# A change to a kernel

A Trainium2 kernel in Tile. Each change is traced through the code before it is run; then its result is given, and at the end why.

## The inputs

From the reference program:

~~~python
kernel_name = 'mk_adaln_attn_ffn_d1_seqx_r4_ac83b5'
~~~

The reference program's inputs, by name, type and shape:

~~~text
x: float32 [2, 1024, 256]
cond_8: float32 [2, 8]
L0_cond_W_base: float32 [256, 256]
L0_cond_b_base: float32 [256]
L0_cond_As: float32 [8, 16, 256]
L0_cond_Bs: float32 [8, 256, 16]
L0_attn_in_proj_w: float32 [1024, 256]
L0_attn_out_proj_w: float32 [256, 512]
L0_attn_conv_w_f: float32 [512, 4]
L0_attn_conv_b_f: float32 [512]
L0_attn_x_proj_w_f: float32 [48, 512]
L0_attn_dt_proj_w_f: float32 [512, 16]
L0_attn_dt_proj_b_f: float32 [512]
L0_attn_A_log_f: float32 [512, 16]
L0_attn_D_f: float32 [512]
L0_attn_conv_w_r: float32 [512, 4]
L0_attn_conv_b_r: float32 [512]
L0_attn_x_proj_w_r: float32 [48, 512]
L0_attn_dt_proj_w_r: float32 [512, 16]
L0_attn_dt_proj_b_r: float32 [512]
L0_attn_A_log_r: float32 [512, 16]
L0_attn_D_r: float32 [512]
L0_cond2_weight: float32 [8, 256, 256]
L0_cond2_mask: float32 [256, 256]
L0_cond2_bias: float32 [256]
L0_ffn_Wg: float32 [256, 8]
L0_ffn_bg: float32 [8]
L0_ffn_W1: float32 [8, 256, 1024]
L0_ffn_W2: float32 [8, 1024, 256]
L0_ffn_W3: float32 [8, 256, 1024]
~~~

## The kernel

This version passes the check below. Parts that the changes do not touch are left out, as marked.

~~~python
from contextlib import ExitStack
from functools import partial
import concourse.bass as bass
import concourse.tile as tile
from concourse import mybir
from concourse.bass import ds, ts
from concourse.masks import make_identity, make_upper_triangular
from concourse._compat import with_exitstack
F32 = mybir.dt.float32
BF16 = mybir.dt.bfloat16
I32 = mybir.dt.int32
AF = mybir.ActivationFunctionType
ALU = mybir.AluOpType
AX = mybir.AxisListType
PSUM = bass.MemoryType.PSUM
P = 128
B, L, DM = 2, 1024, 256
NT = B * L
DI, NS, DTR, DC = 512, 16, 16, 4
NE, HF = 8, 1024
TC = 512
KD = DM // P
KI = DI // P
KH = HF // P
NCH = L // TC
PADX = DC - 1
QW = 32
NI = P // QW
NG = NS // NI
NQ = DI // QW
LORA_SCALE = 2.0
NTC = NT // TC
NTT = NT // P
NBLK = 2 * NTT + NE - 1
FIRST = 8
WBUFS = 3
ROW_B, ROW_C, ROW_DT, XROWS = 0, 32, 64, 80
# ... lines 38 to 61 left out
):
    nc = tc.nc
    const = ctx.enter_context(tc.tile_pool(name="const", bufs=1))
    ident = const.tile([P, P], F32, name="ident")
    make_identity(nc, ident)
    xT = const.tile([P, KD, NT], F32, name="xT")
    xT_src = xT_in.rearrange("(k p) t -> p k t", p=P)
    wbotT = const.tile([P, B, KD, DM], F32, name="wbotT")
    c2_bias_sb = const.tile([P, KD], F32, name="c2_bias_sb")
    moe_dram = ctx.enter_context(tc.tile_pool(name="moe_dram", bufs=1, space=bass.MemoryType.DRAM))
    yrows = moe_dram.tile([NT + P, DM], F32, name="yrows")
    xrows = moe_dram.tile([NT + P, DM], F32, name="xrows")
    xrows0 = moe_dram.tile([L, DM], F32, name="xrows0")
    in_eff = const.tile([P, B, KD, 2 * DI], F32, name="in_eff")
    xp = const.tile([P, KI, L + 2 * PADX], F32, name="xp")
    wg_sb = const.tile([P, KD, NE], F32, name="wg_sb")
    bg_sb = const.tile([P, NE], F32, name="bg_sb")
    logits = const.tile([P, NTT, NE], F32, name="logits")
    consumed = const.tile([P, NE], F32, name="consumed")
    eid = const.tile([P, WBUFS + NBLK], F32, name="eid")
    ctl = const.tile([P, 2, NBLK], I32, name="ctl")
    pair = ctx.enter_context(tc.tile_pool(name="pair", bufs=2))
    small = ctx.enter_context(tc.tile_pool(name="small", bufs=2))
    mamba = ExitStack()
    dram = mamba.enter_context(tc.tile_pool(name="dram", bufs=2, space=bass.MemoryType.DRAM))
    mconst = mamba.enter_context(tc.tile_pool(name="mconst", bufs=1))
    in_bias = mconst.tile([P, 2 * KI], F32, name="in_bias")
    dirs = []
    for tag, (conv_w, conv_b, xprojT, dtprojT, dt_b, a_log, d_skip) in (("f", dir_f), ("r", dir_r)):
        dirs.append(
            dict(
                conv_w=mconst.tile([P, KI, DC], F32, name=f"conv_w_{tag}"),
                conv_b=mconst.tile([P, KI], F32, name=f"conv_b_{tag}"),
                xprojT=mconst.tile([P, KI, XROWS], F32, name=f"xprojT_{tag}"),
                dtprojT=mconst.tile([XROWS, DI], F32, name=f"dtprojT_{tag}"),
                dt_b=mconst.tile([P, KI], F32, name=f"dt_b_{tag}"),
                a=mconst.tile([P, NQ, NG], F32, name=f"a_{tag}"),
                d=mconst.tile([P, KI], F32, name=f"d_{tag}"),
                ddiag=mconst.tile([P, KI, P], F32, name=f"ddiag_{tag}"),
# ... lines 101 to 115 left out
    def ready_dir(rev):
        w = dirs[rev]
        nc.scalar.activation(w["a"], w["a"], AF.Exp)
        nc.gpsimd.tensor_scalar(w["a"], w["a"], -1.0, None, ALU.mult)
        for d in range(KI):
            nc.gpsimd.tensor_scalar(w["ddiag"][:, d, :], ident, w["d"][:, d : d + 1], None, ALU.mult)
    cdiag = mconst.tile([P, KI, DC, P], F32, name="cdiag")
    def conv_diagonals(rev, d):
        for k in range(DC):
            nc.gpsimd.tensor_scalar(
                cdiag[:, d, k, :], ident, dirs[rev]["conv_w"][:, d, k : k + 1], None, ALU.mult
            )
    with (
        tc.tile_pool(name="fold_sb", bufs=1) as fsb,
        tc.tile_pool(name="c2", bufs=1) as c2,
        tc.tile_pool(name="fold_ps", bufs=2, space=PSUM) as fps,
    ):
        w_baseT_sb = fsb.tile([P, KD, DM], F32, name="w_baseT_sb")
        asT_sb = fsb.tile([P, KD, P], F32, name="asT_sb")
        bsT_sb = fsb.tile([P, DM], F32, name="bsT_sb")
        crow_sb = fsb.tile([P, B], F32, name="crow_sb")
        b_base_sb = fsb.tile([P, KD], F32, name="b_base_sb")
        in_projT_sb = fsb.tile([P, KD, 2 * DI], F32, name="in_projT_sb")
# ... lines 139 to 152 left out
        as_ps = fps.tile([P, DM], F32, tag="w", name="as_ps")
        for k in range(KD):
            nc.tensor.transpose(as_ps[:, ts(k, P)], asT_sb[:, k, :], ident)
        as_sb = fsb.tile([P, DM], F32, name="as_sb")
        nc.vector.tensor_copy(as_sb, as_ps)
        bsT_w = fsb.tile([P, B, DM], F32, name="bsT_w")
        w_eff = fsb.tile([P, B, KD, DM], F32, name="w_eff")
        def effective(b):
# ... lines 161 to 163 left out
            for m in range(KD):
                pw = fps.tile([P, DM], F32, tag="w", name=f"pw_{b}_{m}")
# ... lines 166 to 174 left out
        def effective_in(b, n):
            for k in range(KD):
                pe = fps.tile([P, DI], F32, tag="e", name=f"pe_{b}_{k}_{n}")
                for m in range(KD):
                    nc.tensor.matmul(
                        pe,
                        w_eff[:, b, m, ts(k, P)],
                        in_projT_sb[:, m, ts(n, DI)],
                        start=(m == 0),
                        stop=(m == KD - 1),
                    )
                nc.vector.tensor_copy(in_eff[:, b, k, ts(n, DI)], pe)
        def bias_in(n):
            pib = fps.tile([P, KI], F32, tag="w", name=f"pib_{n}")
            for m in range(KI):
                for k in range(KD):
                    nc.tensor.matmul(
                        pib[:, m : m + 1],
                        in_projT_sb[:, k, ds(n * DI + m * P, P)],
                        b_base_sb[:, k : k + 1],
                        start=(k == 0),
                        stop=(k == KD - 1),
                    )
            nc.vector.tensor_copy(in_bias[:, ts(n, KI)], pib)
# ... lines 199 to 207 left out
        c2_w_sb = c2.tile([P, NE, KD, DM], F32, name="c2_w_sb")
        c2_m_sb = c2.tile([P, KD, DM], F32, name="c2_m_sb")
        y_sb = c2.tile([P, B * NE], F32, name="y_sb")
# ... lines 211 to 228 left out
    out_projT_sb = mconst.tile([P, KI, DM], F32, name="out_projT_sb")
# ... lines 230 to 240 left out
    fold = mconst.tile([P, QW], F32, name="fold")
# ... lines 242 to 245 left out
    hpool = mamba.enter_context(tc.tile_pool(name="hpool", bufs=4, **own))
    ring = mamba.enter_context(tc.tile_pool(name="ring", bufs=3, **own))
    ps_b = mamba.enter_context(tc.tile_pool(name="ps_b", bufs=1, space=PSUM, **own))
    ps_a = mamba.enter_context(tc.tile_pool(name="ps_a", bufs=2, space=PSUM, **own))
    ps_y = mamba.enter_context(tc.tile_pool(name="ps_y", bufs=1, space=PSUM, **own))
    ps_m = mamba.enter_context(tc.tile_pool(name="ps_m", bufs=1, space=PSUM, **own))
# ... lines 252 to 258 left out
    def bank(name):
        turn_no[0] += 1
        if starting and turn_no[0] % 3:
            return ps_a.tile([P, TC], F32, tag="da", name=name)
        return ps_m.tile([P, TC], F32, tag="mm", name=name)
    nc.gpsimd.memset(xp[:, :, 0:PADX], 0.0)
    nc.gpsimd.memset(xp[:, :, PADX + L : L + 2 * PADX], 0.0)
    def project(ps, b, m, cols):
        for k in range(KD):
            nc.tensor.matmul(
                ps, in_eff[:, b, k, ts(m, P)], xT[:, k, cols], start=(k == 0), stop=(k == KD - 1)
            )
    def step(product, act=(), hold=1, vector=(), pool=(), then=()):
        return dict(
            product=product,
            act=list(act),
            hold=hold,
            vector=list(vector),
            pool=list(pool),
            then=list(then),
        )
    def step_in(b, c, m):
        box = {}
        def product():
            box["ps"] = bank(f"px_{b}_{c}_{m}")
            project(box["ps"], b, m, ds(b * L + c * TC, TC))
        def evict():
            nc.scalar.activation(
                xp[:, m, ds(PADX + c * TC, TC)],
                box["ps"],
                AF.Identity,
                bias=in_bias[:, m : m + 1],
            )
        return step(product, [evict])
    szs = {}
    def step_gate(i, m):
        b, rev, c = order[i]
        box = {}
        def product():
            if m == 0:
                szs[i] = pair.tile([P, KI, TC], F32, tag="sz", name=f"sz_{i}")
            box["ps"] = bank(f"pz_{i}_{m}")
            project(box["ps"], b, KI + m, ds(b * L + c * TC, TC))
        def evict():
            nc.scalar.activation(
                szs[i][:, m, :], box["ps"], AF.Identity, bias=in_bias[:, KI + m : KI + m + 1]
            )
        return step(product, [evict])
    blocks = {}
    def steps_prepare(i):
        b, rev, c = order[i]
        w = dirs[rev]
        nm = f"{b}_{rev}_{c}"
        blk = blocks[i] = {}
        blk["xc"] = xc = pair.tile([P, KI, TC], F32, tag="xc", name=f"xc_{nm}")
        out = []
        def conv(d):
            box = {}
            def product():
                box["ps"] = bank(f"pcv_{nm}_{d}")
                for k in range(DC):
                    off = c * TC + (2 * PADX - k if rev else k)
                    nc.tensor.matmul(
                        box["ps"],
                        cdiag[:, d, k, :],
                        xp[:, d, ds(off, TC)],
                        start=(k == 0),
                        stop=(k == DC - 1),
                    )
            def evict():
                done = nc.scalar.activation(
                    xc[:, d, :],
                    box["ps"],
                    AF.Silu if starting else AF.Identity,
                    bias=w["conv_b"][:, d : d + 1],
                )
                if starting and d == KI - 1:
                    exp_and_log_after(done)
            return step(product, [evict])
        def exp_and_log_after(done):
            with tc.issue_after(done.ins):
                nc.scalar.preload_act_table_set("natural_log_exp_and_others")
        def silu(v, tag):
            box = {}
            def act1():
                box["e"] = small.tile([P, TC], F32, tag=tag, name=f"silu_{tag}_{nm}")
                nc.scalar.activation(box["e"], v, AF.Exp, scale=-1.0)
            def act2():
                nc.scalar.activation(box["e"], box["e"], AF.Ln, bias=1.0)
            def act3():
                nc.scalar.activation(box["e"], box["e"], AF.Exp, scale=-1.0)
            def multiply():
                nc.gpsimd.tensor_tensor(v, v, box["e"], ALU.mult)
                blk["silus"] = blk.get("silus", 0) + 1
            return [act1, act2, act3], multiply
        def also(st, acts, multiply):
            st.setdefault("also", []).append(step(None, acts, pool=[multiply]))
        def x_proj():
            box = {}
            def product():
                assert starting or blk["silus"] >= (KI + 2 if rev else KI)
                box["ps"] = bank(f"pd_{nm}")
                for k in range(KI):
                    nc.tensor.matmul(
                        box["ps"][0:XROWS, :],
                        w["xprojT"][:, k, :],
                        xc[:, k, :],
                        start=(k == 0),
                        stop=(k == KI - 1),
                    )
            def evict():
                blk["xdbl"] = small.tile([XROWS, TC], F32, tag="xdbl", name=f"xdbl_{nm}")
                nc.scalar.copy(blk["xdbl"], box["ps"][0:XROWS, :])
            def write_c():
                blk["crow"] = dram.tile([NI, NG * TC], F32, tag="crow", name=f"crow_{nm}")
                nc.sync.dma_start(
                    blk["crow"].rearrange("i (s t) -> (i s) t", s=NG),
                    blk["xdbl"][ROW_C : ROW_C + NS, :],
                )
            def read_c(s):
                if s == 0:
                    blk["c4"] = pair.tile([P, NG, TC], F32, tag="c4", name=f"c4_{nm}")
                nc.sync.dma_start(
                    blk["c4"][:, s, :],
                    blk["crow"][:, ts(s, TC)].unsqueeze(1).to_broadcast([NI, QW, TC]),
                )
            reads = [partial(read_c, s) for s in range(NG)]
            return step(product, [evict], then=[write_c, None, *reads])
        def delta(d):
            box = {}
            def product():
                box["ps"] = bank(f"pt_{nm}_{d}")
                nc.tensor.matmul(
                    box["ps"],
                    w["dtprojT"][ROW_DT : ROW_DT + DTR, ts(d, P)],
                    blk["xdbl"][ROW_DT : ROW_DT + DTR, :],
                    start=True,
                    stop=True,
                )
                if d == 0:
                    blk["rows"] = dram.tile([2, DI, TC], F32, tag="rows", name=f"rows_{nm}")
            def tile_(tag):
                box[tag] = small.tile([P, TC], F32, tag=tag, name=f"{tag}_{nm}_{d}")
                return box[tag]
            bias = w["dt_b"][:, d : d + 1]
            adder = nc.vector if starting and d < 2 else nc.gpsimd
            def evict1():
                nc.scalar.activation(tile_("dt"), box["ps"], AF.Relu, bias=bias)
            def evict2():
                nc.scalar.activation(tile_("ev"), box["ps"], AF.Abs, bias=bias)
            def act1():
                nc.scalar.activation(box["ev"], box["ev"], AF.Exp, scale=-1.0)
            def act2():
                nc.scalar.activation(tile_("u"), box["ev"], AF.Identity, bias=1.0)
            def act3():
                nc.scalar.activation(tile_("av"), box["u"], AF.Ln)
            def act4():
                nc.scalar.activation(box["u"], box["u"], AF.Identity, bias=-1.0)
            def add1():
                adder.tensor_tensor(box["ev"], box["ev"], box["u"], ALU.subtract)
            def add2():
                adder.tensor_tensor(box["av"], box["av"], box["ev"], ALU.add)
            def add3():
                adder.tensor_tensor(box["dt"], box["dt"], box["av"], ALU.add)
            def add4():
                adder.tensor_tensor(box["u"], box["dt"], xc[:, d, :], ALU.mult)
            def write1():
                nc.sync.dma_start(blk["rows"][0, ts(d, P), :], box["dt"])
            def write2():
                blk["wrote"] = nc.sync.dma_start(blk["rows"][1, ts(d, P), :], box["u"])
                blk["written"] = d + 1
# ... lines 430 to 437 left out
        if not starting:
            tags = ("ev", "u", "av", "dt")
            for d, tag in enumerate(tags):
                acts, multiply = silu(xc[:, d, :], tag)
                out[d]["act"] += acts
                out[d]["pool"].append(multiply)
                if rev and d in (1, 2):
                    also(out[d], *silu(szs[i][:, d - 1, :], tags[d - 1]))
            out[-1]["hold"] = len(out[-1]["act"])
        if i + 1 < nblk and order[i + 1][1] != rev:
            out[-1]["pool"] += [partial(conv_diagonals, 1 - rev, d) for d in range(KI)]
        out.append(x_proj())
        if rev:
            for d in (2, 3):
# ... lines 452 to 457 left out
        def product():
            assert (i, KI - 1) in taken
            box["ps"] = bank(f"po_{i}_{m}")
            for k in range(KI):
                nc.tensor.matmul(
                    box["ps"],
                    out_projT_sb[:, k, ts(m, P)],
                    ysums[c][:, k, :],
                    start=(k == 0),
                    stop=(k == KI - 1),
                )
        def evict():
            x_m = xT[:, m, ds(b * L + c * TC, TC)]
            nc.vector.tensor_tensor(x_m, x_m, box["ps"], ALU.add)
        return step(product, hold=0, vector=[evict])
    taken = set()
    states, ysums, hbs, spreads, das, quads = {}, {}, {}, {}, {}, {}
    def broadcast_b(i):
        b4 = blocks[i]["b4"] = ps_b.tile([P, NG, TC], F32, tag="b4", name=f"b4_{i}")
        for s in range(NG):
            nc.tensor.matmul(
                b4[:, s, :],
                sel[:, s].rearrange("n i c -> n (i c)"),
                blocks[i]["xdbl"][ROW_B : ROW_B + NS, :],
                start=True,
                stop=True,
            )
    def spread(j):
        i, g = divmod(j, NQ)
        rows = blocks[i]["rows"]
        assert blocks[i].get("written", 0) > g // NI, (i, g)
        out = []
        for w, tag in enumerate(("dt4", "dtx4")):
            t = ring.tile([P, TC], F32, tag=tag, name=f"{tag}_{j}")
            nc.sync.dma_start(
                t, rows[w, ts(g, QW), :].unsqueeze(0).to_broadcast([NI, QW, TC])
            )
            out.append(t)
        spreads[j] = out
    def decay(j, s):
        if j >= total:
            return
        i, g = divmod(j, NQ)
        da = das[j, s] = ps_a.tile([P, TC], F32, tag="da", name=f"da_{j}_{s}")
        a = dirs[order[i][1]]["a"]
        nc.scalar.activation(da, spreads[j][0], AF.Exp, scale=a[:, g, s : s + 1])
    def inject(j):
        i, g = divmod(j, NQ)
        b, rev, c = order[i]
        if i % NCH == 0 and g == 0:
            states[b, rev] = small.tile([P, NQ, NG], F32, tag="state", name=f"state_{i}")
        hb = hbs[j] = hpool.tile([P, NG, TC], F32, tag="hb", name=f"hb_{j}")
        nc.vector.tensor_tensor(
            hb,
            spreads[j][1].unsqueeze(1).to_broadcast([P, NG, TC]),
            blocks[i]["b4"],
            ALU.mult,
        )
    def scan(j, s):
        i, g = divmod(j, NQ)
        b, rev, c = order[i]
        turned = -1 if rev else 1
        h_s = hbs[j][:, s, ::turned]
        nc.vector.tensor_tensor_scan(
            h_s,
            das.pop((j, s))[:, ::turned],
            h_s,
            0.0 if i % NCH == 0 else states[b, rev][:, g, s : s + 1],
            ALU.mult,
            ALU.add,
        )
    def readout(j):
        i, g = divmod(j, NQ)
        b, rev, c = order[i]
        hb = hbs[j]
        if i % NCH != NCH - 1:
            nc.gpsimd.tensor_copy(states[b, rev][:, g, :], hb[:, :, 0 if rev else TC - 1])
        if j + 1 < total:
            nc.gpsimd.tensor_tensor(hb, hb, blocks[i]["c4"], ALU.mult)
            return
        for s in range(NG):
            eng = nc.vector if s == NG - 1 else nc.gpsimd
            eng.tensor_tensor(hb[:, s, :], hb[:, s, :], blocks[i]["c4"][:, s, :], ALU.mult)
    def add_states(group):
        i, g = divmod(group[0], NQ)
        b, rev, c = order[i]
        d = g // NI
        w, xc = dirs[rev], blocks[i]["xc"]
        if g % NI == 0:
            yp = quads[i] = ps_y.tile([P, TC], F32, tag="yp", name=f"yp_{i}_{d}")
            nc.tensor.matmul(
                yp, w["ddiag"][:, d, :], xc[:, d, :], start=True, stop=False, skip_group_check=True
            )
            if rev:
                nc.tensor.matmul(
                    yp, ident, ysums[c][:, d, :], start=False, stop=False, skip_group_check=True
                )
        yp = quads[i]
        for s in range(NG):
            for j in group:
                q = j % NI
                nc.tensor.matmul(
                    yp[ts(q, QW), :],
                    fold,
                    hbs[j][:, s, :],
                    start=False,
                    stop=(s == NG - 1),
                    tile_position=(0, q * QW),
                    skip_group_check=True,
# ... lines 567 to 569 left out
    def take(i, d):
        b, rev, c = order[i]
        if not rev and d == 0:
            ysums[c] = pair.tile([P, KI, TC], F32, tag="ysum", name=f"ysum_{i}")
        yp, ysum = quads[i], ysums[c]
        taken.add((i, d))
        if rev:
            nc.vector.tensor_tensor(ysum[:, d, :], szs[i][:, d, :], yp, ALU.mult)
        else:
            nc.scalar.copy(ysum[:, d, :], yp)
    outs, b_left = {}, []
    def last_out(m, ks):
        if m not in outs:
            if m == 0:
                outs[m] = ps_m.tile([P, TC], F32, tag="mm", name="po_last_0")
            else:
                b_left.append(ps_b.tile([P, NG, TC], F32, tag="b4", name="b_left"))
                outs[m] = b_left[0][:, NG - 1, :]
        for k in ks:
            nc.tensor.matmul(
                outs[m],
                out_projT_sb[:, k, ts(m, P)],
                ysums[order[-1][2]][:, k, :],
                start=(k == 0),
                stop=(k == KI - 1),
            )
    XT = in_eff[:, 0, :, 0:TC]
    xr = in_eff[:, 0, :, TC : 2 * TC].rearrange("p h (q m) -> p h q m", m=DM)
    NQC = TC // P
    NT0 = L // P
    def rows_product(px, t, m):
        for k in range(KD):
            nc.tensor.matmul(
                px,
                wbotT[:, t * TC // L, k, ts(m, P)],
                xT[:, k, ts(t, TC)],
                start=(k == 0),
                stop=(k == KD - 1),
            )
    def rows_evict(px, m):
        nc.scalar.activation(XT[:, m, :], px, AF.Identity, bias=c2_bias_sb[:, m : m + 1])
    def rows_sum(t, m):
        acc = xT[:, m, ts(t, TC)]
        nc.gpsimd.tensor_tensor(acc, acc, XT[:, m, :], ALU.add)
    def logits_product(plog):
        for q in range(NQC):
            for k in range(KD):
                nc.tensor.matmul(
                    plog[:, q, :],
                    XT[:, k, ts(q, P)],
                    wg_sb[:, k, :],
                    start=(k == 0),
                    stop=(k == KD - 1),
                )
    def logits_evict(plog, t):
        nc.vector.tensor_tensor(
            logits[:, ts(t, NQC), :], plog, bg_sb.unsqueeze(1).to_broadcast([P, NQC, NE]), ALU.add
        )
    def turn_rows(pt, h):
        for q in range(2):
            for k in range(KD):
                nc.tensor.transpose(pt[:, q, ts(k, P)], XT[:, k, ts(2 * h + q, P)], ident)
    def turn_evict(pt, h):
        nc.scalar.copy(xr[:, h], pt)
    def write_rows(t, h, eng):
        for dest in (xrows, xrows0)[: 2 if t < NCH else 1]:
            eng.dma_start(
                dest[ds(t * TC + h * 2 * P, 2 * P), :].rearrange("(q p) m -> p q m", p=P), xr[:, h]
            )
    def steps_rows(t):
        def banked(shape, product, evict, nm):
            box = {}
            def start():
                n = 1
                for k in shape[1:]:
                    n *= k
                ps = bank(nm)[:, 0:n]
                if len(shape) == 3:
                    ps = ps.rearrange("p (a b) -> p a b", a=shape[1])
                box["ps"] = ps
                product(ps)
            return start, lambda: evict(box["ps"])
        out = []
        for m in range(KD):
            start, evict = banked(
                [P, TC], partial(rows_product, t=t, m=m), partial(rows_evict, m=m), f"pX_{t}_{m}"
            )
            sums = [partial(rows_sum, t, k) for k in range(KD)] if m == KD - 1 else []
            out.append(step(start, [evict], pool=sums))
        start, evict = banked([P, NQC, NE], logits_product, partial(logits_evict, t=t), f"plog_{t}")
        out.append(step(start, hold=0, vector=[evict]))
        for h in range(2):
            start, evict = banked(
                [P, 2, DM], partial(turn_rows, h=h), partial(turn_evict, h=h), f"pxr_{t}_{h}"
            )
            out.append(step(start, [evict], then=[partial(write_rows, t, h, nc.sync)]))
        return out
    col = const.tile([P, P], F32, name="col")
    col128 = const.tile([P, NBLK], F32, name="col128")
    rank = const.tile([P, NE], F32, name="rank")
    place = const.tile([P, 3], F32, name="place")
    tilenum = const.tile([P, NTT], F32, name="tilenum")
    ones = const.tile([P, P], BF16, name="ones")
    earlier = const.tile([P, P], BF16, name="earlier")
    def routing_constants():
        def iota(t, pattern, base=0, per_partition=0):
            nc.gpsimd.iota(
                t,
                pattern=pattern,
                base=base,
                channel_multiplier=per_partition,
                allow_small_or_imprecise_dtypes=True,
            )
# ... lines 683 to 688 left out
        nc.gpsimd.memset(place[:, 2:3], 0.0)
        make_upper_triangular(nc, earlier, val=1.0, diag=False)
        nc.gpsimd.memset(ones, 1.0)
        nc.gpsimd.tensor_tensor(earlier, earlier, ones, ALU.subtract)
        nc.gpsimd.memset(eid[:, 0:WBUFS], -1.0)
    gates_of, index_of = {}, {}
    def routing(ph, f32, bf16, hoff):
# ... lines 696 to 698 left out
        V = nc.vector
        E = nc.gpsimd if ph == 0 else V
        G = [P, nt, NE]
        def tiles(flat_, **sizes):
            names = " ".join(sizes)
            return flat_.rearrange(f"p ({names}) -> p {names}", **sizes)
# ... lines 705 to 712 left out
        nc.gpsimd.memset(seg[:, :, 0:1], 0.0)
        rank_b = rank.unsqueeze(1).to_broadcast(G)
        def argmax(i, logit):
            top, hot = tops[:, i], hots[:, i]
            return [
                lambda: V.tensor_reduce(top, logit, AX.X, ALU.max),
                lambda: V.tensor_tensor(
                    hot, logit, top.unsqueeze(2).to_broadcast(G), ALU.is_equal
                ),
                lambda: V.tensor_tensor(hot, hot, rank_b, ALU.mult),
                lambda: V.tensor_reduce(win, hot, AX.X, ALU.max),
                lambda: V.tensor_tensor(hot, rank_b, win.unsqueeze(2).to_broadcast(G), ALU.is_equal),
            ]
        mine = logits[:, 0:nt, :]
# ... lines 727 to 746 left out
        def number(i):
            return lambda: E.tensor_copy(vals[:, 0, ts(i, nt)], tilenum[:, 0:nt])
# ... lines 749 to 774 left out
        def rank_product(ps):
            box["rank"] = ps[:, 0 : npairs + NE]
            pr = ps[:, 0:npairs]
            nc.tensor.matmul(
                pr, ones, cum.rearrange("p e t -> p (e t)"), start=True, stop=False
            )
            nc.tensor.matmul(
                pr, earlier, picked.rearrange("p e t -> p (e t)"), start=False, stop=True
            )
            nc.tensor.matmul(
                ps[:, npairs : npairs + NE], ones, cum[:, :, nt - 1], start=True, stop=True
            )
        r["rank"] = rank_product
        r["rank_out"] = [lambda: nc.scalar.copy(ranked, box["rank"])]
        K = nt
# ... lines 790 to 792 left out
        FB = [P, NE, K]
# ... lines 794 to 814 left out
        ET = [P, NE, nt]
# ... lines 816 to 844 left out
        OK = [P, n2, nb + 1]
# ... lines 846 to 863 left out
        after = tiles(f32(nb * NE), k=nb, e=NE)
        AB = [P, nb, NE]
# ... lines 866 to 881 left out
        PARTS = 4
        HV = [P, n2 // PARTS, 5, nb]
        def values(part):
            return lambda: E.tensor_tensor(
                hv[:, part],
                hot[:, part].unsqueeze(2).to_broadcast(HV),
                vals[:, :, part].rearrange("p c n -> p n c").unsqueeze(3).to_broadcast(HV),
                ALU.mult,
            )
        r["values"] = [values(ts(k, n2 // PARTS)) for k in range(PARTS)]
        def places_hot(i):
# ... lines 893 to 904 left out
            HO = [P, nt, P]
            return [
                lambda: E.tensor_tensor(
                    hoff[i],
                    col.unsqueeze(1).to_broadcast(HO),
                    off[:, ts(i, nt)].unsqueeze(2).to_broadcast(HO),
                    ALU.is_equal,
                )
# ... lines 913 to 916 left out
        def slots_product(ps):
            box["slots"] = ps[:, 0 : 5 * nb]
            for n in range(n2):
                nc.tensor.matmul(
                    box["slots"],
                    hoff[n // nt][:, n % nt, :],
                    hv[:, n].rearrange("p c k -> p (c k)"),
                    start=(n == 0),
                    stop=(n == n2 - 1),
                )
        r["slots"] = slots_product
        r["slots_out"] = [lambda: nc.scalar.copy(slots, box["slots"])]
        gate = gates_of[ph] = const.tile([P, nb], F32, name=f"gate_{ph}")
        index = index_of[ph] = const.tile([P, nb], I32, name=f"index_{ph}")
# ... lines 931 to 946 left out
    def slot_of(j):
        ph = int(j >= FIRST)
        return ph, j - ph * FIRST
    def gather(j, xg):
        ph, k = slot_of(j)
        nc.gpsimd.indirect_dma_start(
            out=xg,
            out_offset=None,
            in_=xrows if ph else xrows0,
            in_offset=bass.IndirectOffsetOnAxis(ap=index_of[ph][:, k : k + 1], axis=0),
        )
# ... lines 958 to 967 left out
    def load_first(part):
        if not first_expert:
            first_expert.append(nc.sync.value_load(ctl[0:1, 0, 0:1], min_val=0, max_val=NE - 1))
        e = ds(first_expert[0], 1)
        w1_sb, w3_sb, w2_sb = wbufs[0]
# ... lines 973 to 982 left out
    def load_weights(j):
        if j < WBUFS:
            wbufs.append(
                (
                    pair.tile([P, KD, HF], F32, tag="sz", name=f"w1_{j}"),
                    pair.tile([P, KD, HF], F32, tag="xc", name=f"w3_{j}"),
                    pair.tile([P, KH, DM], F32, tag="c4", name=f"w2_{j}"),
# ... lines 990 to 999 left out
    with tc.high_priority():
        last = []
        for st in [step_in(0, 0, m) for m in range(KI)] + steps_prepare(0):
            st["product"]()
            for f in st["act"] + st["pool"]:
                f()
            if st["pool"]:
                for f in st["then"]:
                    f()
            else:
                last += [f for f in st["then"] if f]
            if blocks[0].get("written") == 2 and last:
                with tc.issue_after(blocks[0]["wrote"].ins):
                    for f in last:
                        f()
                last = []
    starting = False
    ready_dir(1)
    def background(i):
        b, rev, c = order[i]
        new = [k for k in range(1, nblk) if order[k][0] != order[k - 1][0]]
        first = [step_in(0, 1, m) for m in range(KI)] if i == 0 else []
        out = [step_out(i - 1, m) for m in range(KD)] if i and order[i - 1][1] else []
        between = []
        if i + 1 in new:
            between += [step_in(b + 1, 1, m) for m in range(KI)]
        if i + 2 in new:
            between += [step_in(b + 1, 0, m) for m in range(KI)]
        if i + 2 < nblk and order[i + 2][1]:
            between += [step_gate(i + 2, m) for m in range(KI)]
        if i + 1 == nblk:
            return t00[2:] + out + [rank_step] + t11 + [None, slot_step]
        *conv, x_proj, d0, d1, d2, d3 = steps_prepare(i + 1)
        assert len(conv) == KI
        deltas = [d0, d1, d2, d3]
        tail = []
        if i + 3 == nblk:
            tail = t01[:2]
        elif i + 2 == nblk:
            between, tail = t01[2:] + t00[:1], t00[1:2]
        rest = [None, x_proj]
        for st in deltas:
            rest += [st, between.pop(0) if between else None]
        return first + conv[:2] + out + conv[2:] + rest + between + tail
    t01, t00, t11 = (steps_rows(t) for t in (1, 0, NCH + 1))
    extra = {}
    def beside(i, g, **what):
        at = extra.setdefault(i * NQ + g, dict(sp=[], act=[], vector=[], pool=[]))
        for k, fs in what.items():
            at[k] += fs
    beside(5, 0, pool=[routing_constants])
    r0 = {}
    def route_first():
        slots = [
            small.tile([P, TC], F32, tag=tag, name=f"route_{tag}") for tag in ("dt", "ev", "u")
        ]
        free = [0] * len(slots)
        def f32(n):
            k = next(k for k in range(len(slots)) if free[k] + n <= TC)
            free[k] += n
            return slots[k][:, free[k] - n : free[k]]
        half = small.tile([P, 2 * TC], BF16, tag="av", name="route_av")
        used = [0]
        def bf16(n):
            used[0] += n
            assert used[0] <= 2 * TC
            return half[:, used[0] - n : used[0]]
        hoff = [
            small.tile([P, NT0, P], BF16, tag=tag, name=f"hoff_0_{tag}") for tag in ("dt", "ev")
        ]
        r0.update(routing(0, f32, bf16, hoff))
        r0["xg"] = small.tile([P, 2, DM], F32, tag="u", name="xg_first")
        halves = small.tile([P, 2, DM], F32, tag="av", name="zeros")
# ... lines 1073 to 1075 left out
    def zero(t0, n):
        nc.sync.dma_start(
            yrows[ds(t0 * P, n * P), :].rearrange("(t p) m -> p t m", p=P),
            r0["zeros"].unsqueeze(1).to_broadcast([P, n, DM]),
        )
    def zero_spare():
        nc.sync.dma_start(xrows[NT : NT + P, :], r0["zeros"])
        zero(NTT, 1)
    def run(*keys):
        def f():
            for k in keys:
                for g in r0[k]:
                    g()
        return [f]
    def run_rank():
        return r0["rank"](bank("prank"))
    def run_slots():
        return r0["slots"](bank("pslot"))
# ... lines 1094 to 1096 left out
    for k in range(4):
        beside(last_block, 1 + k, sp=[partial(zero, k * NTT // 4, NTT // 4)])
    beside(last_block, 5, sp=[zero_spare])
    beside(last_block, 0, act=[route_first])
    beside(last_block, 1, vector=run("first"))
    beside(last_block, 2, vector=run("second"))
    beside(last_block, 3, vector=run("picked", "cum"))
    beside(last_block, 4, act=run("exp"))
    beside(last_block, 5, pool=run("denominator"))
    beside(last_block, 6, vector=run("inverse", "counts", "ends"))
    beside(last_block, 7, vector=run("places"), pool=run("gates"))
    beside(last_block, 8, vector=run("blocks"))
    beside(last_block, 9, vector=run("experts"), pool=run("hot_0"))
    beside(last_block, 10, pool=run("hot_1", "values"))
    beside(last_block, 13, pool=run("index") + [lambda: gather(0, r0["xg"][:, 0, :])])
    beside(last_block, 14, pool=[lambda: gather(1, r0["xg"][:, 1, :])])
    for k in range(4):
        beside(last_block, 11 + k, sp=[partial(load_first, k)])
    beside(last_block, 14, sp=[lambda: load_weights(1)])
    traced = nc.cur_bb.bb.instructions
    pinned = {}
    def pin(start):
        no_sync = mybir.DependencyInfo(
            mybir.DependencyClass.NoSync, mybir.DependencyReason.DATA
        )
        for ins in traced[start:]:
            if ins.engine in pinned:
                tc.add_manual_dep(ins, pinned[ins.engine], no_sync, reason="in order")
            pinned[ins.engine] = ins.name
    AHEAD = 2
    ACT_CAP, POOL_CAP = 6, 2
    steps, held = [], 0
    act_q, pool_q, vec_q, takes, sp_q = [], [], [], {}, {}
    def begin(st):
        nonlocal held
        st["product"]()
        held = st["hold"] + len(st["vector"])
        for one in [st, *st.get("also", ())]:
            for k, f in enumerate(one["act"]):
                frees = one is st and k < st["hold"]
                act_q.append((f, frees, one if k == len(one["act"]) - 1 else None))
        vec_q.extend(st["vector"])
    def after_act(j, st):
        if st["pool"]:
            pool_q.extend((f, st if k == len(st["pool"]) - 1 else None) for k, f in enumerate(st["pool"]))
        else:
            after_pool(j, st)
    def after_pool(j, st):
        for k, f in enumerate(st["then"]):
            if f:
                sp_q.setdefault(j + (1 if st["pool"] else 1 + k), []).append(f)
    mark = len(traced)
    broadcast_b(0)
    for j in range(AHEAD):
        spread(j)
    decay(0, 0)
    decay(0, 1)
    pin(mark)
    for j in range(total):
        mark = len(traced)
        i, g = divmod(j, NQ)
        if g == 0:
            steps += background(i)
        for f in sp_q.pop(j, ()):
            f()
        if j + AHEAD < total:
            spread(j + AHEAD)
        more = extra.pop(j, dict(sp=[], act=[], vector=[], pool=[]))
        for f in more["sp"]:
            f()
        inject(j)
        acts = []
        if ("act", j) in takes:
            acts.append((takes.pop(("act", j)), False, None))
        while act_q and len(acts) < ACT_CAP:
            acts.append(act_q.pop(0))
        for f, frees, st in acts:
            f()
            held -= frees
            if st:
                after_act(j, st)
        for f in more["act"]:
            f()
        if g == NQ - 1 and i + 1 < nblk:
            broadcast_b(i + 1)
        if steps and not held:
            st = steps.pop(0)
            if st:
                begin(st)
        if j and g % 2 == 0:
            add_states((j - 2, j - 1))
            i0, g0 = divmod(j - 2, NQ)
            if g0 % NI == NI - 2:
                rev0 = order[i0][1]
                takes["vec" if rev0 else "act", j + 1 if rev0 else j + 2] = partial(
                    take, i0, g0 // NI
                )
        if j + KD >= total:
            last_out(j + KD - total, range(KI - 1))
        for s in range(NG):
            scan(j, s)
            decay(j + (s + 2) // NG, (s + 2) % NG)
            if s == 1 and ("vec", j) in takes:
                takes.pop(("vec", j))()
            elif s == NG - 2:
                for f in more["vector"]:
                    f()
            elif s == NG - 1 and vec_q:
                vec_q.pop(0)()
                held -= 1
        for f, st in [pool_q.pop(0) for _ in range(min(POOL_CAP, len(pool_q)))]:
            f()
            if st:
# ... lines 1210 to 1213 left out
        pin(mark)
    assert not (steps or act_q or pool_q or vec_q or sp_q or extra or takes)
    NH = HF // TC
    def hidden(j, n, xs, pa, pb, h):
        w1_sb, w3_sb, _ = wbufs[j % WBUFS]
        for w_sb, ps in ((w1_sb, pa), (w3_sb, pb)):
            for k in range(KD):
                nc.tensor.matmul(
                    ps, xs[:, k, :], w_sb[:, k, ts(n, TC)], start=(k == 0), stop=(k == KD - 1)
                )
        nc.scalar.activation(h, pa, AF.Silu)
        nc.vector.tensor_tensor(h, h, pb, ALU.mult)
    mark = len(traced)
    last_t = NTC - NCH
    add_states((total - 2, total - 1))
    xg = r0["xg"][:, 0, :]
    nc.vector.tensor_scalar(xg, xg, gates_of[0][:, 0:1], None, ALU.mult)
    pt = b_left[0][:, 0, 0:DM].rearrange("p (k t) -> p k t", k=KD)
    for k in range(KD):
# ... lines 1233 to 1235 left out
    h_first = small.tile([P, TC], F32, tag="dt", name="h_0_0")
# ... lines 1237 to 1244 left out
    work = ctx.enter_context(tc.tile_pool(name="work", bufs=2, **own))
    gath = ctx.enter_context(tc.tile_pool(name="gath", bufs=6, **own))
    moe = ctx.enter_context(tc.tile_pool(name="moe", bufs=1, **own))
    ps_ab = ctx.enter_context(tc.tile_pool(name="ps_ab", bufs=2, space=PSUM, **own))
    ps_t = ctx.enter_context(tc.tile_pool(name="ps_t", bufs=2, space=PSUM, **own))
    ps_o = ctx.enter_context(tc.tile_pool(name="ps_o", bufs=2, space=PSUM, **own))
    def scale(j):
        ph, k = slot_of(j)
        xg = coming[j]
        nc.vector.tensor_scalar(xg, xg, gates_of[ph][:, k : k + 1], None, ALU.mult)
    def turn(j):
        xg = coming.pop(j)
        pt = ps_t.tile([P, KD, P], F32, tag="t", name=f"pxs_{j}")
        for k in range(KD):
            nc.tensor.transpose(pt[:, k, :], xg[:, ts(k, P)], ident)
        xs = work.tile([P, KD, P], F32, tag="xs", name=f"xs_{j}")
        nc.vector.tensor_copy(xs, pt)
        return xs
    def first_layer(j, n, xs):
        pa = ps_ab.tile([P, TC], F32, tag="pa", name=f"pA_{j}_{n}")
        pb = ps_ab.tile([P, TC], F32, tag="pb", name=f"pB_{j}_{n}")
        h = work.tile([P, TC], F32, tag=f"h{n}", name=f"h_{j}_{n}")
        hidden(j, n, xs, pa, pb, h)
        return h
    def turn_hidden(j, h):
        hT = work.tile([P, KH, P], F32, tag="hT", name=f"hT_{j}")
        per = TC // P
        for n in range(NH):
            pt = ps_t.tile([P, per, P], F32, tag="t", name=f"phT_{j}_{n}")
            for k in range(per):
                nc.tensor.transpose(pt[:, k, :], h[n][:, ts(k, P)], ident)
            copy = nc.scalar.copy if n % 2 == 0 else nc.vector.tensor_copy
            copy(hT[:, ts(n, per), :], pt)
        return hT
    def second_layer(j, hT):
        w2_sb = wbufs[j % WBUFS][2]
        po = ps_o.tile([P, DM], F32, tag="po", name=f"pO_{j}")
        for k in range(KH):
            nc.tensor.matmul(po, hT[:, k, :], w2_sb[:, k, :], start=(k == 0), stop=(k == KH - 1))
        y = work.tile([P, DM], F32, tag="y", name=f"y_{j}")
        nc.scalar.copy(y, po)
        ph, k = slot_of(j)
        nc.gpsimd.indirect_dma_start(
            out=yrows,
            out_offset=bass.IndirectOffsetOnAxis(ap=index_of[ph][:, k : k + 1], axis=0),
            in_=y,
            in_offset=None,
            compute_op=ALU.add,
        )
    GATHERS = 3
    coming = {1: r0["xg"][:, 1, :]}
    def fetch(j):
        coming[j] = gath.tile([P, DM], F32, tag="xg", name=f"xg_{j}")
        gather(j, coming[j])
    made = []
    def made_of(dtype, n):
        made.append(moe.tile([P, n], dtype, name=f"route_{len(made)}"))
        return made[-1]
    hoff = [moe.tile([P, NTT, P], BF16, name=f"hoff_1_{i}") for i in range(2)]
    r1 = routing(1, partial(made_of, F32), partial(made_of, BF16), hoff)
    def rank_1():
        r1["rank"](ps_o.tile([P, NE * NTT + NE], F32, tag="po", name="prank_1"))
    def slots_1():
        r1["slots"](ps_o.tile([P, 5 * (NBLK - FIRST)], F32, tag="po", name="pslot_1"))
    slices = [
# ... lines 1310 to 1313 left out
        r1["rank_out"] + r1["counts"] + r1["ends"] + r1["places"],
        r1["blocks"][:3],
        r1["blocks"][3:],
        r1["values"][:2],
        r1["values"][2:],
# ... lines 1319 to 1322 left out
    ]
    assert 3 * (FIRST - GATHERS - 1) + 1 == len(slices)
    def route(j):
        if j and slices:
            for f in slices.pop(0):
                f()
    mark = len(traced)
    for j in range(2, GATHERS):
        fetch(j)
    xs, before = r0["xs"], None
    for j in range(NBLK):
        if j + 1 < NBLK:
            scale(j + 1)
        h = [first_layer(j, 0, xs) if j else h_first]
        route(j)
        hT = turn_hidden(j - 1, before) if j else None
        for n in range(1, NH):
            h.append(first_layer(j, n, xs))
        if not j:
            for m in range(KD):
                px = ps_t.tile([P, TC], F32, tag="t", name=f"pX_{last_t}_{m}")
# ... lines 1344 to 1351 left out
        if not j:
            plog = ps_o.tile([P, NQC, NE], F32, tag="po", name=f"plog_{last_t}")
            logits_product(plog)
            logits_evict(plog, last_t)
            for k in range(2):
                pt = ps_t.tile([P, 2, DM], F32, tag="t", name=f"pxr_{last_t}_{k}")
# ... lines 1358 to 1367 left out
        before = h
    second_layer(NBLK - 1, turn_hidden(NBLK - 1, before))
    pin(mark)
    yrs = [pair.tile([P, L // P, DM], F32, tag="ysum", name=f"yr_{b}") for b in range(B)]
# ... lines 1372 to 1374 left out
    for t in range(NTC):
        yr = yrs[t // NCH][:, ts(t % NCH, NQC), :]
        for m in range(KD):
            pt = ps_ab.tile([P, TC], F32, tag="pa" if m == 0 else "pb", name=f"pyT_{t}_{m}")
# ... lines 1379 to 1383 left out
def kernel(**inputs):
# ... lines 1385 to 1388 left out
    def rows(v):
        return np.reshape(v, (-1, P)).T
# ... lines 1391 to 1424 left out
    for name, v in laid.items():
        v = np.ascontiguousarray(v)
        arrays[f"in_{name}_dram"] = v
        ap[name] = nc.dram_tensor(
            f"in_{name}_dram", v.shape, mybir.dt.from_np(v.dtype), kind="ExternalInput"
        ).ap()
    out = nc.dram_tensor("out_0_dram", (DM, NT), F32, kind="ExternalOutput").ap()
# ... lines 1432 to 1446 left out
~~~

## The check

Each version is built for the chip and then run in the instruction-level simulator with its race detector on. The run must end, and the outputs must be finite and agree with the reference within bounds. A version can fail by a data race, a semaphore race, a deadlock, NaN or inf, wrong values, a read of memory that it has not written, or a refusal by the build. The simulator fills memory that was never written with NaN and refuses most reads of bytes that still belong to an earlier tile. Tile gives a tile its slot at its first write; tiles of one tag take their slots in the order in which the code first writes them, while other ready work may be reordered; a deadlock over slots is found when the kernel is built.

## Change 1, to the kernel above

~~~diff
--- before.py
+++ after.py
@@ -507,12 +507,17 @@
         if i % NCH == 0 and g == 0:
             states[b, rev] = small.tile([P, NQ, NG], F32, tag="state", name=f"state_{i}")
         hb = hbs[j] = hpool.tile([P, NG, TC], F32, tag="hb", name=f"hb_{j}")
-        nc.vector.tensor_tensor(
-            hb,
-            spreads[j][1].unsqueeze(1).to_broadcast([P, NG, TC]),
-            blocks[i]["b4"],
-            ALU.mult,
-        )
+        parts = [slice(s, s + 1) for s in range(NG)] if g == 0 else [slice(0, NG)]
+        return [
+            partial(
+                nc.vector.tensor_tensor,
+                hb[:, s, :],
+                spreads[j][1].unsqueeze(1).to_broadcast([P, s.stop - s.start, TC]),
+                blocks[i]["b4"][:, s, :],
+                ALU.mult,
+            )
+            for s in parts
+        ]
     def scan(j, s):
         i, g = divmod(j, NQ)
         b, rev, c = order[i]
@@ -1124,7 +1129,7 @@
                 tc.add_manual_dep(ins, pinned[ins.engine], no_sync, reason="in order")
             pinned[ins.engine] = ins.name
     AHEAD = 2
-    ACT_CAP, POOL_CAP = 6, 2
+    ACT_CAP, POOL_CAP = 4, 2
     steps, held = [], 0
     act_q, pool_q, vec_q, takes, sp_q = [], [], [], {}, {}
     def begin(st):
@@ -1145,6 +1150,13 @@
         for k, f in enumerate(st["then"]):
             if f:
                 sp_q.setdefault(j + (1 if st["pool"] else 1 + k), []).append(f)
+    def next_act(j):
+        nonlocal held
+        f, frees, st = act_q.pop(0)
+        f()
+        held -= frees
+        if st:
+            after_act(j, st)
     mark = len(traced)
     broadcast_b(0)
     for j in range(AHEAD):
@@ -1164,17 +1176,13 @@
         more = extra.pop(j, dict(sp=[], act=[], vector=[], pool=[]))
         for f in more["sp"]:
             f()
-        inject(j)
-        acts = []
+        injects = inject(j)
+        injects.pop(0)()
         if ("act", j) in takes:
-            acts.append((takes.pop(("act", j)), False, None))
-        while act_q and len(acts) < ACT_CAP:
-            acts.append(act_q.pop(0))
-        for f, frees, st in acts:
-            f()
-            held -= frees
-            if st:
-                after_act(j, st)
+            act_q.insert(0, (takes.pop(("act", j)), False, None))
+        for _ in range(min(4 if i!=4 else 6, len(act_q))):
+            next_act(j)
+        late = min(2, len(act_q)) if i!=4 else 0
         for f in more["act"]:
             f()
         if g == NQ - 1 and i + 1 < nblk:
@@ -1195,6 +1203,11 @@
             last_out(j + KD - total, range(KI - 1))
         for s in range(NG):
             scan(j, s)
+            if injects:
+                injects.pop(0)()
+            if s >= NG - 2 and late:
+                next_act(j)
+                late -= 1
             decay(j + (s + 2) // NG, (s + 2) % NG)
             if s == 1 and ("vec", j) in takes:
                 takes.pop(("vec", j))()
~~~

### Trace

1. The diff, hunk by hunk.
 - `inject`: it now returns a list of `partial` multiplies, four one-plane parts when `g == 0`, else one part. It touches `hb`, the `dtx4` spread tile and the PSUM tile `b4`.
 - `ACT_CAP` 6 becomes 4. The replaced loop uses literals.
 - `next_act(j)` is new: it pops one entry of `act_q`, lowers `held` and calls `after_act`.
 - Main loop: the first part is run, a due take goes to the head of `act_q`, then four acts run (six in block 4), and `late = min(2, len(act_q))`.
 - Scan loop: remaining parts run after each scan, and late acts run at s=2 and s=3, before `decay`.

2. Constants: NI=4, NG=4, NQ=16, KI=4, KD=2. `order` is partly unseen, but `i % NCH`, the `states[b, rev]` use and the `new` list give eight blocks: 0,1 forward, 2,3 reverse, 4,5 forward, 6,7 reverse, so total is 128.

3. Is a plane scanned before it is injected? At g=0, part 0 runs before the loop; `scan(j, 0)` is followed by part 1, scan 1 by part 2, scan 2 by part 3. Three parts remain and four trips pop them, so the list empties. At g≠0 the only part runs first. All are Vector instructions in `pin` order, with Tile adding the data waits. Shapes are [P,1,512] on all three operands, with one PSUM input. Closed by `injects.pop(0)()` standing before the next `scan`.

4. Can the late reads of `b4` or `dtx4` meet a slot reuse? `broadcast_b(i + 1)` is traced at g=15, and the split reads are at g=0. Ring tile j+3 is traced in iteration j+1, after j's parts. No cycle arises.

5. Does the act split alter how many acts run per iteration? Old: up to 6, the take included. New: up to 4 plus 2, the take included. The set is the same, but the last two are traced after `if steps and not held:`. A freeing act that lands late therefore postpones the next step by one iteration. The place to look is a step with a long hold: `out[-1]["hold"] = len(out[-1]["act"])` makes the fourth conv hold 4 (evict plus three silu acts).

6. Forward preparation: each conv has 4 acts, so conv 3 clears in the first four unless a take shares the iteration. Takes for forward blocks fall at g≡2 mod 4. Block 0: conv 3 begins at j=7 and its acts run at j=8, with no take. Block 3 has no act takes. Block 4: conv0, conv1, two outs, conv2, conv3 begin at g=0..5, and conv 3's acts meet a take at g=6, five acts in all. The literal 6 for `i!=4` covers that, so no delay there.

7. Reverse preparation: convs 1 and 2 have 3 extra acts by `also`, so 4, 7, 7, 4.
 - Block 0 uses 18 steps, j=0..17. Block 1 begins conv0 at j=18. At j=22 the queue is take + 2 + 4 = 7; both versions leave one act and begin the `None` at j=23. No change; its last gate begins at j=32.
 - Block 2: conv0 at j=33, conv3 at j=36. At j=37 the queue is 2 + 4 = 6. Old: all six run and `None` goes at j=37. New: four run, held is 2, and `None` goes at j=38. The remaining x_proj, four deltas and four `step_in` end at j=47, still inside the block. Delay absorbed.
 - Block 3's sixteen steps fill j=48..63, block 4's fill 64..79.

8. Block 5 has 4 convs, `None`, x_proj, 8 delta/gate steps and two tail steps. conv0 at j=80. The take at j=82 makes 8 acts, leaving 2; j=83 leaves 3; at j=84 the queue is 7, and either version leaves one conv 3 act. `None` goes at j=85 in both. The last tail step begins at j=96, a carry of one in both versions.

9. Block 6 (j=96..111) has 15 steps. conv0 begins at 97, conv1 at 98 (the take at 98 makes 5 acts, one late), conv2 at 99, conv3 at 100. Acts: j=99 runs 6 of 7, leaving 1; j=100 runs 6 of 8, leaving 2; j=101 has 2 + 4 = 6. Old: all six run before the test, `None` at 101, x_proj 102, deltas and `between` 103..110, tail `t00[1:2]` at 111. New: held is 2 at the test, `None` at 102, x_proj 103, the eight at 104..111, and the tail at 112. That is g=0 of block 7.

10. Is the carry harmless in block 7? Its steps are `t00[2:] + out + [rank_step] + t11 + [None, slot_step]`, and the routing work is fixed to iterations by `beside`. `t00[2]` is the logits step for t=0, `step(start, hold=0, vector=[evict])`. Old: begun at g=0, and its `logits_evict` popped from `vec_q` at s=3 of g=0. New: begun at g=1, evict at s=3 of g=1.

11. The reader is `beside(last_block, 1, vector=run("first"))`, run at `elif s == NG - 2`, which is s=2 of g=1. The body of "first" is partly omitted, but `mine = logits[:, 0:nt, :]` and the `argmax` list (`tensor_reduce(top, logit, ...)`) show routing phase 0 reading the first NT0=8 logits tiles. Columns 0..3 are written only by `logits_evict(plog, 0)`. In the new trace that write comes one scan after the read, and Vector follows trace order through `pin`. Tile derives waits from traced accesses, so the write becomes a write after the read, with no race.

12. Were those bytes written earlier under the same name? `t01` writes `ts(1, NQC)`, columns 4..7, so the tile has its slot and the build does not stop. `logits` belongs to `const`, opened first and never released, so columns 0..3 hold the NaN fill.

13. Do later fixed items break too? The rank product moves from g=5 to g=6, while `counts` runs at g=6. The slot product moves from g=12 to g=13, while `run("index")` is at g=13. In the old count, slot at g=12 gives its evict at g=13, ahead of the Pool work, which just fits; this agrees with the passing kernel and supports the count. Line 1094-1096, where the two steps are built, is left out; the logits fault does not need it.

14. Asserts: x_proj's silu count and the `written` and `taken` asserts gain time from a later begin. The block 7 slot step starts at g=13, so the queues still empty by g=15. No build stop is seen.

15. Forecast: the split multiply is sound. The delayed hold in block 6 pushes the t=0 logits past the argmax at j=113, which is fixed on every schedule. The first fault met should be a read of the never-written part of `logits`; NaN would be its consequence.

Verdict before the run: it reads memory that it has not written, or goes out of bounds (chance of passing: 7 in 100).

### Result

The version read memory that it had not written, or went out of bounds.

~~~text
RuntimeError: Attempt to read data for sbuf tensor logits_75 (id: 14) accessed memory that's partially uninitialized
~~~

## Trying a fix

Steps 9 and 11 found it: the partially unwritten `logits_75` is `logits`, read by "first" at j=113, before the evict. Block 6 needs its six acts before the hold test, as block 4 has; the `late` split stays in blocks whose schedules have slack.

~~~diff
--- before.py
+++ after.py
@@ -1181,7 +1181,7 @@
         if ("act", j) in takes:
             act_q.insert(0, (takes.pop(("act", j)), False, None))
-        for _ in range(min(4 if i!=4 else 6, len(act_q))):
+        for _ in range(min(6 if i in (4, 6) else 4, len(act_q))):
             next_act(j)
-        late = min(2, len(act_q)) if i!=4 else 0
+        late = 0 if i in (4, 6) else min(2, len(act_q))
         for f in more["act"]:
             f()
~~~

At j=101 all six acts run before the test, so `None` begins there and `t00[1:2]` at j=111. The logits step begins at j=112 and its evict precedes the argmax at j=113. Block 7 has short act queues, so its rank and slot steps keep their old iterations. The remaining risk is a miscounted carry out of block 2 or 5, or a left-out delta hold; both carries appear absorbed or unchanged. Chance of passing: 90 in 100.

The patched version passed the check.

The pass confirms that six early acts in block 6 cure the fault: `None` is back at j=101. Block 6 gives up its late acts. "stays in blocks whose schedules have slack" is false of block 5, which enters block 6 with its carry of one; its `None` is at 85 either way. Naming "first" as reader guessed at left-out lines. No run tested the split multiply alone, and the patched version was not run on a chip.

## Why change 1 failed

The rule comes from the message: in the simulator, bytes never written may not be read by a Vector instruction such as this `tensor_reduce`. In the passing kernel, up to six acts ran before `if steps and not held:`, and that kept the t=0 logits step an iteration ahead of a reader that `beside` fixes.

A chip (not run) would route on stale SBUF bytes, since the code itself puts the read first.

The trace in hindsight. The forecast was right, and by the right cause. Steps 9, 10 and 11 decided it, and they hold on a recount. One reason in step 14 is false: the `written` assert does not gain time from a later begin. `spread(j + AHEAD)` checks it at fixed iterations, and `write2` of a delta sets it, so deltas that begin one iteration later cost it one iteration. It still held, since the build reached the simulator. In step 6, "the literal 6 for `i!=4`" should read as the else branch, which applies where `i` is 4.

Steps 7 to 9 rest partly on the left-out body after `for d in (2, 3):`, which probably queues two more silus; the trace never says so, and its delta counts assume that no hold slips there.

The failing run leaves step 13's later slips, rank at g=6 and slots at g=13, untested. By the same count the patched version has neither: its rank step is back at g=5 and its slot step at g=12.

To carry over. When work is moved past the test that starts the next step in a hand-built schedule, recount each hold and the carry between blocks up to the readers fixed to iterations, such as those set by `beside`.
